# A change to a kernel

A Trainium2 kernel in raw Bass. Each change is traced through the code before it is run; then its result is given, and at the end why.

## The inputs

From the reference program:

~~~python
kernel_name = 'mk_xattn_ffn_d2_seqx_r8_2c94a7'
~~~

The reference program's inputs, by name, type and shape:

~~~text
x: float32 [32, 128, 128]
ctx_1024: float32 [32, 128, 128]
L0_xattn_Wq: float32 [128, 128]
L0_xattn_bq: float32 [128]
L0_xattn_Wk: float32 [128, 128]
L0_xattn_bk: float32 [128]
L0_xattn_Wv: float32 [128, 128]
L0_xattn_bv: float32 [128]
L0_xattn_Wo: float32 [128, 128]
L0_xattn_bo: float32 [128]
L0_ffn_clip_x: float32 [1]
L0_ffn_clip_down: float32 [1]
L0_ffn_w_gate: float32 [352, 128]
L0_ffn_w_up: float32 [352, 128]
L0_ffn_w_down: float32 [128, 352]
L1_xattn_Wq: float32 [128, 128]
L1_xattn_Wk: float32 [128, 128]
L1_xattn_Wv: float32 [128, 128]
L1_xattn_bv: float32 [128]
L1_xattn_Wo: float32 [128, 128]
L1_xattn_bo: float32 [128]
L1_ffn_gate_w: float32 [16, 128]
L1_ffn_expert_bias: float32 [16]
L1_ffn_w1: float32 [16, 128, 128]
L1_ffn_w2: float32 [16, 128, 128]
L1_ffn_w3: float32 [16, 128, 128]
L1_ffn_sw1: float32 [128, 128]
L1_ffn_sw2: float32 [128, 128]
L1_ffn_sw3: float32 [128, 128]
~~~

## The kernel

This version passes the check below. Parts that the changes do not touch are left out, as marked.

~~~python
from contextlib import ExitStack, contextmanager
import concourse.bass as bass
from concourse import mybir
F32 = mybir.dt.float32
F16 = mybir.dt.float16
BF16 = mybir.dt.bfloat16
ALU = mybir.AluOpType
ACT = mybir.ActivationFunctionType
AX = mybir.AxisListType
ABSMAX = bass.bass_isa.ReduceOp.absmax
P = 128
B = 32
S = 128
D = 128
H = 16
DK = D // H
HG = 4
NG = H // HG
CB = 4
CT = CB * S
NC = B // CB
NT = B * S
# ... lines 23 to 41 left out
def span(n, size):
    return slice(n * size, (n + 1) * size) if isinstance(n, int) else bass.ds(n * size, size)
def pipeline(eng, stages, peel=2):
    deepest = max(lag for lag, _ in stages)
    assert deepest <= peel and peel % 2 == 0
    for n in range(peel):
        for lag, stage in stages:
            if n >= lag:
                stage(n - lag, (n - lag) % 2)
    with every(eng, peel, NC, 2) as c:
        for u in range(2):
            for lag, stage in stages:
                stage(c + (u - lag) if u != lag else c, (u - lag) % 2)
    for n in range(NC, NC + deepest):
        for lag, stage in stages:
            if n - lag < NC:
                stage(n - lag, (n - lag) % 2)
def build(nc, x, ctxT, w, consts, outT):
    ds = bass.ds
    with ExitStack() as top:
# ... lines 62 to 65 left out
        X = sb("X", [P, B, D])
        XNT = sb("XNT", [P, NT])
        STATS = sb("STATS", [P, B, 6])
        MEAN = sb("MEAN", [P, B])
        RSTD = sb("RSTD", [P, B])
        tmpB = sb("tmpB", [P, 4, B])
# ... lines 72 to 87 left out
        QD = [half[:, n * 8192:(n + 1) * 8192].rearrange("p (g h t) -> p g h t", g=NG, h=HG) for n in (0, 1)]
        KD = [half[:, n * 8192:(n + 1) * 8192].rearrange("p (g h t) -> p g h t", g=NG, h=HG) for n in (2, 3)]
        QP = [half[:, 32768 + n * 2048:32768 + (n + 1) * 2048].rearrange("p (g t) -> p g t", g=NG) for n in (0, 1)]
        KP = [half[:, 36864 + n * 2048:36864 + (n + 1) * 2048].rearrange("p (g t) -> p g t", g=NG) for n in (0, 1)]
        bank = [top.enter_context(nc.psum_tensor(f"bank{n}", [P, 512], F32)) for n in range(8)]
# ... lines 93 to 127 left out
        def ln_transpose(tag, XN):
            normed, turned, kept = sem(f"normed_{tag}"), sem(f"turned_{tag}"), sem(f"xnt_kept_{tag}")
            FREE = 2
            with nc.Block() as block:
                @block.vector
                def _(dve):
                    with every(dve, 0, NC, 2) as c:
                        for u in range(2):
# ... lines 136 to 140 left out
                            ins.then_inc(normed, 1)
                @block.tensor
                def _(pe):
                    pe.sem_inc(turned, FREE)
                    with every(pe, 0, NC, 2) as c:
                        for u in range(2):
                            pe.wait_ge(normed, c + u + 1)
# ... lines 148 to 158 left out
        def projections(L, qk, vs):
            t = f"L{L}"
            with ExitStack() as own:
# ... lines 162 to 165 left out
                normed, turned, kept = sem(f"x_normed_{t}"), sem(f"x_turned_{t}"), sem(f"xnt_kept_{t}")
# ... lines 167 to 173 left out
                with nc.Block() as block:
                    @block.gpsimd
                    def _(pool):
                        def add_bias(n, u):
                            pool.wait_ge(normed, n + 1)
# ... lines 179 to 189 left out
                    def _(sp):
                        def load(n, u):
                            sp.wait_ge(v_mm, n + 1)
                            sp.dma_start(CX[:, u, :], ctxT[:, span(n, CT)]).then_inc(cx_in[u], 16)
                        def store(n, u):
                            sp.wait_ge(lo, n * 2 + (2 + 2 * FREE))
                            for part in range(4):
                                sp.dma_start(qk[part, :, span(n, CT)], HL[:, u, part, :]).then_inc(stored[u], 16)
                            sp.wait_ge(vc, n + (1 + FREE))
                            sp.dma_start(vs[:, span(n, CB * H * VW)], VS[:, u, :, :]).then_inc(stored[u], 16)
                        pipeline(sp, [(0, load), (2, store)])
                        for u in range(2):
                            sp.wait_ge(stored[u], 16 * NSTORE * (NC // 2 + 1))
                    @block.tensor
                    def _(pe):
                        def turn(n, u):
                            pe.wait_ge(normed, n + 1)
# ... lines 207 to 213 left out
                            pe.wait_ge(cx_in[u], (n - u) * 8 + 16)
                            nc.tensor.matmul(bank[4 * u + 1][:, :], WK[:, L, :], CX[:, u, :],
                                             start=True, stop=True).then_inc(k_mm, 1)
                            pe.wait_ge(vc, n + 1)
                            for j in range(CB):
                                ins = nc.tensor.matmul(bank[4 * u + 2][:, j * D:(j + 1) * D],
                                                       CX[:, u, j * S:(j + 1) * S], WV[:, L, :],
                                                       start=True, stop=True)
                            ins.then_inc(v_mm, 1)
                            pe.wait_ge(kept, n + (1 + FREE))
                            nc.tensor.matmul(bank[4 * u][:, :], WQ[:, L, :], XNT[:, span(n, CT)],
                                             start=True, stop=True).then_inc(q_mm, 1)
                        pe.sem_inc(v_mm, FREE)
                        pe.sem_inc(turned, FREE)
                        pipeline(pe, [(1, turn), (2, project)])
                    @block.scalar
                    def _(act):
                        def keep(n, u):
                            act.wait_ge(turned, n + (1 + FREE))
                            nc.scalar.copy(XNT[:, span(n, CT)], bank[4 * u + 3][:, :]).then_inc(kept, 1)
                        def halves(n, u):
                            act.wait_ge(stored[u], (n - u) * (16 * NSTORE // 2) + 16 * NSTORE)
                            act.wait_ge(k_mm, n + 1)
                            nc.scalar.activation(HL[:, u, 2, :], bank[4 * u + 1][:, :], ACT.Identity,
                                                 bias=bqk[:, L, 1:2]).then_inc(hi, 1)
                            act.wait_ge(v_mm, n + (1 + FREE))
                            nc.scalar.copy(VS[:, u, :, 0:DK],
                                           bank[4 * u + 2][:, :].rearrange("p (m d) -> p m d", d=DK)).then_inc(vc, 1)
                            act.wait_ge(q_mm, n + 1)
                            nc.scalar.activation(HL[:, u, 0, :], bank[4 * u][:, :], ACT.Identity,
                                                 bias=bqk[:, L, 0:1]).then_inc(hi, 1)
                        act.sem_inc(vc, FREE)
                        act.sem_inc(kept, FREE)
                        for u in range(2):
                            act.sem_inc(stored[u], 16 * NSTORE)
                        act.wait_ge(ones, 1)
                        pipeline(act, [(1, keep), (2, halves)])
                    @block.vector
                    def _(dve):
                        def normalise(n, u):
                            dve.wait_ge(turned, n + 1)
                            for j in range(CB):
                                b = span(n * CB + j, 1)
                                ins = nc.vector.tensor_scalar(XN[:, u, j, :], X[:, b, :], MEAN[:, b], RSTD[:, b],
                                                              ALU.subtract, ALU.mult)
                            ins.then_inc(normed, 1)
                        def lows(n, u):
                            for k, part in enumerate((1, 0)):
                                dve.wait_ge(hi, n * 2 + (k + 1))
                                nc.vector.scalar_tensor_tensor(
                                    HL[:, u, 2 * part + 1, :], bank[4 * u + part][:, :], bqk[:, L, part:part + 1],
                                    HL[:, u, 2 * part, :], ALU.add, ALU.subtract).then_inc(lo, 1)
                        dve.sem_inc(lo, 2 * FREE)
                        pipeline(dve, [(0, normalise), (2, lows)])
        def attention(L, qk, vs):
            t = f"L{L}"
            causal = L == 1
            with ExitStack() as own:
                def osb(name, shape, dt=F32):
                    return own.enter_context(nc.sbuf_tensor(f"{name}{L}", shape, dt))
                VR = osb("VR", [P, 2, CB, H, VW])
                M = osb("M", [P, 2, H])
                MT = osb("MT", [H, 2, S], F16)
                PT = osb("PT", [P, 4, HG * S])
                OT = osb("OT", [P, 2, HG * S])
                REC = osb("REC", [P, 2, H])
                OQ = osb("OQ", [P, 2, D])
                OF = osb("OF", [P, 2, S])
                max_in = [sem(f"maxima_operands_loaded{u}_{t}") for u in range(2)]
                prob_in = [sem(f"probs_operands_loaded{u}_{t}") for u in range(2)]
                s_mm, maxed = sem(f"scores_ready_{t}"), sem(f"maxima_taken_{t}")
                m_turned, m_kept = sem(f"maxima_turned_{t}"), sem(f"maxima_kept_{t}")
                m_in = [sem(f"maxima_row_loaded{u}_{t}") for u in range(2)]
                st_mm, exped = sem(f"scores_T_ready_{t}"), sem(f"probs_ready_{t}")
                pv = sem(f"pv_done_{t}")
                ot_kept, turned = sem(f"out_T_kept_{t}"), sem(f"out_turned_{t}")
                recd, normed = sem(f"denominators_inverted_{t}"), sem(f"out_normalised_{t}")
                of_turned, of_kept = sem(f"out_F_turned_{t}"), sem(f"out_F_kept_{t}")
                proj, added = sem(f"out_projected_{t}"), sem(f"residual_added_{t}")
                otz, hidden = sem(f"out_banks_zeroed_{t}"), sem(f"probs_hidden_{t}")
# ... lines 294 to 300 stand in the diff
                        step(s, s, False)
                    with every(eng, LO, HI, 8) as s0:
                        for u in range(8):
                            step(s0 + u if u else s0, (LO + u) % 8, True)
                    for s in range(HI, STEPS):
                        step(s, s % 8, False)
                def alive(s, loop, lag):
                    return loop or 0 <= s - lag < B
                def wait(eng, semaphore, s, loop, scale, offset):
                    if loop or scale * s + offset > 0:
                        eng.wait_ge(semaphore, s * scale + offset)
                with nc.Block() as block:
                    if causal:
                        @block.gpsimd
                        def _(pool):
                            def hide(s, r, loop, g):
                                probs = PT[:, g, :].rearrange("p (h t) -> p h t", h=HG)
                                wait(pool, exped, s, loop, NG, g + 1)
                                pool.sem_inc(taken, 1)
                                nc.gpsimd.affine_select(probs[:, :, 1:], probs[:, :, 1:], [[0, HG], [1, S - 1]],
                                                        ALU.is_gt, 0.0, base=1, channel_multiplier=-1)
                                nc.gpsimd.affine_select(probs[:, :, 0:1], probs[:, :, 0:1], [[0, HG], [0, 1]],
                                                        ALU.is_ge, 0.0, base=0,
# ... lines 324 to 331 stand in the diff
                        q_hi, q_lo, k_hi, k_lo = range(4)
                        def part_rows(n, c):
                            return qk[n].rearrange("(g r) t -> r g t", g=NG)[:, :, span(c, CT)]
                        def part_heads(n, c):
                            return qk[n].rearrange("(g h d) t -> h d g t", g=NG, h=HG)[:, :, :, span(c, CT)]
                        def maxima_loads(c, u):
                            loads = [(QP[u][0:R, :, :], part_rows(q_hi, c))]
                            for h in range(HG):
                                loads.append((KD[u][DK * h:DK * (h + 1), :, h, :], part_heads(k_hi, c)[h]))
                            return loads
                        def probs_loads(c, u):
                            loads = [(KP[u][R * n:R * (n + 1), :, :], part_rows(part, c))
                                     for n, part in enumerate((k_hi, k_lo, k_hi))]
                            for n, part in enumerate((q_hi, q_hi, q_lo)):
                                for h in range(HG):
                                    a = R * n + DK * h
                                    loads.append((QD[u][a:a + DK, :, h, :], part_heads(part, c)[h]))
                            return loads
                        def v_load(c, u):
                            return [(VR[:, u].rearrange("p b h v -> p (b h v)"), vs[:, span(c, CB * H * VW)])]
                        def issue(loads, semaphore):
                            for dst, src in loads:
                                sp.dma_start(dst, src).then_inc(semaphore, 16)
                        def store_maxima(s, r, loop):
                            u, tok = r // CB, slice(r % CB * S, (r % CB + 1) * S)
                            wait(sp, m_kept, s, loop, 1, 1)
# ... lines 358 to 384 stand in the diff
                            for u in (1, 0):
                                for i in range(CB):
                                    step(k if u else k + 1, i, u)
                        for i in range(CB):
                            step(NC - 1, i, 1, maxima=False, start=False)
                        store_maxima(B - 1, 7, False)
                    @block.tensor
                    def _(pe):
                        def scores(s, r, loop, g):
                            u, tok = r // CB, slice(r % CB * S, (r % CB + 1) * S)
                            if g == 0 and r % CB == 0:
                                wait(pe, max_in[u], s, loop, 2 * NMAX, 16 * NMAX - 2 * NMAX * r)
                            wait(pe, maxed, s, loop, NG, g - 1)
                            out = bank[g % 2][:, :]
                            if causal:
                                nc.tensor.matmul(out, identb, maskS, start=True, stop=False)
                            nc.tensor.matmul(out, QP[u][0:MROW, g, tok], KD[u][0:MROW, g, :, tok],
                                             start=not causal, stop=True).then_inc(s_mm, 1)
                        def scores_T(s, r, loop, g):
                            u, tok = r // CB, slice(r % CB * S, (r % CB + 1) * S)
                            if g == 0:
                                if r % CB == 0:
                                    wait(pe, prob_in[u], s, loop, 2 * NPROB, 16 * NPROB - 2 * NPROB * r)
                                wait(pe, m_in[r % 2], s, loop, 8, 16 - 8 * (r % 2))
                            wait(pe, exped, s, loop, NG, g - 1)
                            out = bank[2 + g % 2][:, :]
                            nc.tensor.matmul(out, KP[u][0:MROW + 1, g, tok], QD[u][0:MROW + 1, g, :, tok],
# ... lines 412 to 418 stand in the diff
                            if g == 0:
                                wait(pe, ot_kept, s, loop, 1, -1)
                            for h in range(HG):
                                ins = nc.tensor.matmul(bank[4 + r % 2][32 * h:32 * h + VW, g * S:(g + 1) * S],
                                                       VR[:, r // CB, r % CB, HG * g + h, :],
                                                       PT[:, g, h * S:(h + 1) * S], start=True, stop=True,
                                                       tile_position=(0, 32 * h))
# ... lines 426 to 433 stand in the diff
                                                          OT[:, r % 2, g * S:(g + 1) * S], identf[:, :])
                            ins.then_inc(turned, 1)
                        def turn_normed(s, r, loop):
                            wait(pe, normed, s, loop, 1, 1)
                            wait(pe, added, s, loop, 1, 0)
                            nc.tensor.transpose(bank[7][:, 0:S], OQ[:, r % 2, :], identf[:, :]).then_inc(of_turned, 1)
                        def project_out(s, r, loop):
                            wait(pe, of_kept, s, loop, 1, 1)
                            nc.tensor.matmul(bank[7][:, S:S + D], OF[:, r % 2, :], WO[:, L, :],
                                             start=True, stop=True).then_inc(proj, 1)
                        def step(s, r, loop):
                            def at(lag):
                                return s - lag if lag else s, (r - lag) % 8, loop
# ... lines 447 to 465 stand in the diff
                    def _(dve):
                        def normalise(s, r, loop):
                            wait(dve, turned, s, loop, 1, 1)
                            wait(dve, of_turned, s, loop, 1, -1)
                            out = bank[6][:, :].rearrange("p (h v) -> p h v", v=32)
                            nc.vector.reciprocal(REC[:, r % 2, :].unsqueeze(2), out[:, :, DK:DK + 1]).then_inc(recd, 1)
                            wait(dve, recd, s, loop, 1, 1)
                            nc.vector.tensor_tensor(OQ[:, r % 2, :].rearrange("p (h d) -> p h d", d=DK), out[:, :, 0:DK],
                                                    REC[:, r % 2, :].unsqueeze(2).to_broadcast([P, H, DK]),
                                                    ALU.mult).then_inc(normed, 1)
                        def maxima(s, r, loop, g):
                            if g == 0:
                                wait(dve, m_turned, s, loop, 1, -1)
                            wait(dve, s_mm, s, loop, NG, g + 1)
                            nc.vector.tensor_reduce(M[:, r % 2, HG * g:HG * (g + 1)],
                                                    bank[g % 2][:, :].rearrange("p (h t) -> p h t", t=S),
                                                    AX.X, ALU.max).then_inc(maxed, 1)
                        def residual(s, r, loop):
                            wait(dve, proj, s, loop, 1, 1)
                            xs = X[:, ds(s, 1), :].rearrange("p o d -> p (o d)") if loop else X[:, s, :]
                            st = STATS[:, ds(s, 1), :].rearrange("p o d -> p (o d)") if loop else STATS[:, s, :]
                            nc.vector.tensor_tensor(xs, bank[7][:, S:S + D], xs, ALU.add).then_inc(added, 1)
                            wait(dve, added, s, loop, 1, 1)
# ... lines 489 to 500 stand in the diff
                    @block.scalar
                    def _(act):
                        def probs(s, r, loop, g):
                            wait(act, st_mm, s, loop, NG, g + 1)
                            wait(act, pv, s, loop, NG, g - 3)
                            nc.scalar.activation(PT[:, g, :], bank[2 + g % 2][:, :], ACT.Exp,
                                                 scale=SCALE).then_inc(exped, 1)
                        def keep_maxima(s, r, loop):
                            wait(act, m_turned, s, loop, 1, 1)
                            wait(act, m_in[r % 2], s, loop, 8, -8 * (r % 2))
                            nc.scalar.mul(MT[:, r % 2, :], bank[6][0:H, 0:S], -1.0 / MSCALE).then_inc(m_kept, 1)
                        def keep_out_T(s, r, loop):
                            wait(act, pv, s, loop, NG, NG)
                            wait(act, turned, s, loop, 1, -1)
                            nc.scalar.copy(OT[:, r % 2, :], bank[4 + r % 2][:, :]).then_inc(ot_kept, 1)
                        def keep_out_F(s, r, loop):
                            wait(act, of_turned, s, loop, 1, 1)
                            wait(act, proj, s, loop, 1, -1)
                            nc.scalar.copy(OF[:, r % 2, :], bank[7][:, 0:S]).then_inc(of_kept, 1)
                        def step(s, r, loop):
# ... lines 521 to 535 stand in the diff
        SWX = sb("SWX", [P, 2 * NI])
        SACT = sb("SACT", [P, 2])
        INV = sb("INV", [P, 2])
        AMX = sb("AMX", [P, 2, 2])
        WGT = sb("WGT", [P, 2, INNER], BF16)
        WDT = sb("WDT", [P, NI, D], BF16)
        SDB = sb("SDB", [P, D])
        def ffn_weights():
            with ExitStack() as own:
                WR = own.enter_context(nc.sbuf_tensor("WR", [P, 2 * NI, D], F32))
                WDR = own.enter_context(nc.sbuf_tensor("WDR", [P, INNER], F32))
                clips = own.enter_context(nc.sbuf_tensor("clips", [P, 2], F32))
                ISW = own.enter_context(nc.sbuf_tensor("ISW", [P, 2 * NI + 1], F32))
                sd_diag = own.enter_context(nc.sbuf_tensor("sd_diag", [P, D], F32))
                ffn_in, clips_in, packed_in, x_in = (sem(f"{n}_loaded") for n in ("ffn_weights", "clips", "packed", "x"))
                expd, chain, quantised = sem("clips_exped"), sem("prep_chain"), sem("weights_quantised")
                turned, made, padded = sem("weights_turned"), sem("biases_made"), sem("short_tiles_padded")
                full = sum(rows == P for rows in ROWS)
                ffn = []
                for k, name in enumerate(("w_gate", "w_up")):
                    ffn.append((WR[:, NI * k:NI * k + full, :],
                                w[name][0:P * full, :].rearrange("(i p) d -> p i d", p=P)))
                    ffn.append((WR[0:ROWS[-1], NI * k + full, :], w[name][P * full:INNER, :]))
                ffn.append((WDR[:, :], w["w_down"]))
                packed_loads = [(packed[:, :], consts["packed"]), (packedb[:, :], consts["packedb"]),
                                (bor[:, :, :], w["bo"])]
                with nc.Block() as block:
                    @block.sync
                    def _(sp):
                        for n in range(NC):
                            sp.dma_start(X[:, CB * n:CB * (n + 1), :],
                                         x[CB * n:CB * (n + 1)].rearrange("b s d -> s b d")).then_inc(x_in, 16)
                    @block.gpsimd
                    def _(pool):
                        for k in range(2):
                            nc.gpsimd.memset(WR[ROWS[-1]:P, NI * k + NI - 1, :], 0.0).then_inc(padded, 1)
                        nc.gpsimd.memset(HBUF[ROWS[-1]:P, NI - 1, :], 0.0).then_inc(padded, 1)
                        pool.wait_ge(padded, 3)
                        nc.gpsimd.memset(ARENA[:, 0:ZEROED], 0.0)
                    @block.vector
                    def _(dve):
                        count = [0]
                        def link(ins):
                            count[0] += 1
                            ins.then_inc(chain, 1)
                            dve.wait_ge(chain, count[0])
                        nc.vector.memset(onesf[:, :], 1.0).then_inc(made, 1)
                        dve.wait_ge(ffn_in, 16 * len(ffn))
                        dve.wait_ge(padded, 2)
                        nc.vector.tensor_reduce(SW[:, 0:2 * NI], WR[:, :, :], AX.X, ALU.max, apply_absolute_value=True)
                        link(nc.vector.tensor_reduce(SW[:, 2 * NI:], WDR[:, :], AX.X, ALU.max, apply_absolute_value=True))
                        link(nc.vector.tensor_scalar(SW[:, :], SW[:, :], 1.0 / QMAX, None, ALU.mult))
                        link(nc.vector.reciprocal(ISW[:, :], SW[:, :]))
                        for k in range(2 * NI):
                            m = WR[0:ROWS[k % NI], k, :]
                            nc.vector.tensor_scalar(m, m, ISW[0:ROWS[k % NI], k:k + 1], MAGIC, ALU.mult, ALU.add)
                        link(nc.vector.tensor_scalar(WDR[:, :], WDR[:, :], ISW[:, 2 * NI:], MAGIC, ALU.mult, ALU.add))
                        nc.vector.tensor_scalar(WR[:, :, :], WR[:, :, :], MAGIC, QMAX, ALU.subtract,
                                                ALU.min).then_inc(quantised, 1)
                        nc.vector.tensor_scalar(WDR[:, :], WDR[:, :], MAGIC, QMAX, ALU.subtract,
                                                ALU.min).then_inc(quantised, 1)
                        dve.wait_ge(packed_in, 16 * len(packed_loads))
                        nc.vector.tensor_scalar(sd_diag[:, :], identf, SW[:, 2 * NI:], None, ALU.mult).then_inc(made, 1)
                        for L in range(2):
                            nc.vector.tensor_scalar(BVW[:, L, :], identf, 0.0, bvc[:, L:L + 1],
                                                    ALU.mult, ALU.add).then_inc(made, 1)
                        dve.wait_ge(x_in, 16 * NC)
                        for b in range(B):
                            nc.vector.bn_stats(STATS[:, b, :], X[:, b, :])
                        dve.wait_ge(expd, 1)
                        link(nc.vector.tensor_scalar(SIG[:, :], SIG[:, :], 1.0, None, ALU.add))
                        link(nc.vector.reciprocal(SIG[:, :], SIG[:, :]))
                    @block.scalar
                    def _(act):
                        for dst, src in ffn:
                            act.dma_start(dst, src).then_inc(ffn_in, 16)
                        for dst, src in packed_loads:
                            act.dma_start(dst, src).then_inc(packed_in, 16)
                        for n, name in enumerate(("clip_x", "clip_down")):
                            act.dma_start(clips[:, n:n + 1], w[name].partition_broadcast(P)).then_inc(clips_in, 16)
# ... lines 616 to 667 left out
        def normalise_and_amax(XN):
            chain, maxed, reduced, scaled = sem("x_normed"), sem("x_amax_part"), sem("x_amax_all"), sem("x_scale")
            STEP = 16
            with nc.Block() as block:
                @block.vector
                def _(dve):
                    with every(dve, 0, B, STEP) as b0:
# ... lines 675 to 679 left out
                    dve.wait_ge(chain, B // STEP)
# ... lines 681 to 836 left out
        def router(gscr):
            with ExitStack() as own:
# ... lines 839 to 842 left out
                T8 = osb("T8", [P, B, 8])
                RAW, BI, GT_, EQ, SC, SC2 = (osb(n, [P, B, E]) for n in ("RAW", "BI", "GTR", "EQ", "SC", "SC2"))
                CNT = osb("CNT", [P, B])
# ... lines 846 to 852 left out
                with nc.Block() as block:
                    @block.sync
                    def _(sp):
                        sp.dma_start(GW[:, :], w["gate_w"]).then_inc(gw_in, 16)
                        sp.dma_start(EB[:, :], w["expert_bias"].partition_broadcast(P)).then_inc(gw_in, 16)
                        for n, (a, b) in enumerate((("w1", "sw1"), ("w3", "sw3"), ("w2", "sw2"))):
                            dst = w_raw[:, n * n_w:(n + 1) * n_w].rearrange("p (e i) -> p e i", i=D)
                            sp.dma_start(dst[:, 0:E, :], w[a]).then_inc(w_in, 16)
                            sp.dma_start(dst[:, E, :], w[b]).then_inc(w_in, 16)
                        sp.wait_ge(g_kept, 1)
                        to = gscr.rearrange("e (T n k) -> n e T k", T=4, n=8)
                        for n in range(8):
                            sp.dma_start(to[n], GTT[E * n:E * (n + 1), :, :]).then_inc(g_out, 16)
                        sp.wait_ge(g_out, 16 * 8)
# ... lines 867 to 873 left out
                    def _(pe):
# ... lines 875 to 879 left out
                        for b in range(B):
# ... lines 881 to 902 left out
                    def _(dve):
# ... lines 904 to 908 left out
                        full = [P, B, E]
# ... lines 910 to 914 left out
                        for b in range(B):
# ... lines 916 to 941 left out
        def experts(gscr):
# ... lines 943 to 945 left out
            with ExitStack() as own:
# ... lines 947 to 962 left out
                def passes(eng, stages):
                    def one(c, first=False):
                        for j in range(ITEMS):
                            for lag, stage in stages:
                                if not first or j >= lag:
                                    stage(c, j - lag)
# ... lines 969 to 971 left out
                    for j in range(max(lag for lag, _ in stages)):
                        for lag, stage in stages:
                            if j < lag:
                                stage(NC, j - lag)
                def chunk(c, j):
                    return c + j // EN if j // EN else c
                with nc.Block() as block:
                    @block.sync
                    def _(sp):
                        def load(c, u):
                            tok = slice((c + u) * CT, (c + u + 1) * CT) if isinstance(c, int) else ds((c + u) * CT, CT)
                            sp.dma_start(G[u], gscr[:, tok].partition_broadcast(P)).then_inc(g_in[u], 16)
                        for u in range(2):
                            load(0, u)
                        with every(sp, 2, NC, 2) as c:
                            for u in range(2):
                                sp.wait_ge(hid, (c + (u - 1)) * EN + FREE)
# ... lines 989 to 1035 left out
                    def _(act):
# ... lines 1037 to 1048 left out
                        def make_hi(c, j):
# ... lines 1050 to 1053 left out
                            if j % EN == 4 and not (isinstance(c, int) and c == 0 and j == 4):
# ... lines 1055 to 1081 left out
        vs = [nc.dram_tensor(f"v_scratch{L}", [P, B * H * VW], F32, kind="Internal").ap() for L in range(2)]
# ... lines 1083 to 1099 left out
def kernel(**inputs):
# ... lines 1101 to 1136 left out
    return np.ascontiguousarray(r.results[0]["outT"].T).reshape(B, S, D)
~~~

## The check

Each version is built for the chip and then run in the instruction-level simulator with its race detector on. The run must end, and the outputs must be finite and agree with the reference within bounds. A version can fail by a data race, a semaphore race, a deadlock, NaN or inf, wrong values, a read of memory that it has not written, or a refusal by the build. The simulator fills memory that was never written with NaN and refuses most reads of bytes that still belong to an earlier tile.

## Change 1, to the kernel above

~~~diff
--- before.py
+++ after.py
@@ -294,7 +294,7 @@
                 taken = sem(f"probs_taken_{t}")
                 NMAX = 1 + HG
                 NPROB = 3 + 3 * HG + 1
-                STEPS = B + 5
+                STEPS = B + 6
                 LO, HI = 6, 30
                 def steps(eng, step):
                     for s in range(LO):
@@ -324,8 +324,8 @@
                                                         channel_multiplier=-1).then_inc(hidden, 1)
                             def step(s, r, loop):
                                 for g in range(NG):
-                                    if alive(s, loop, 2):
-                                        hide(s - 2, (r - 2) % 8, loop, g)
+                                    if alive(s, loop, 3):
+                                        hide(s - 3, (r - 3) % 8, loop, g)
                             steps(pool, step)
                     @block.sync
                     def _(sp):
@@ -358,27 +358,25 @@
                             sp.dma_start(QD[u][MROW:MROW + 1, :, :, tok].rearrange("p g h t -> p (g h) t"),
                                          MT[:, r % 2, :]).then_inc(m_in[r % 2], 16)
                         def step(k, i, u, maxima=True, start=True, finish=True):
+                            if i or not isinstance(k, int) or k:
+                                s, r = k * CB + (i - 1), (u * CB + i - 1) % 8
+                                store_maxima(s, r, not isinstance(k, int))
                             if maxima:
                                 if i == 0:
                                     sp.wait_ge(s_mm, k * (CB * NG))
                                 issue(maxima_loads(k + 1, 1 - u)[:2] if i == 0 else maxima_loads(k + 1, 1 - u)[i + 1:i + 2],
                                       max_in[1 - u])
-                            if i or not isinstance(k, int) or k:
-                                s, r = k * CB + (i - 1), (u * CB + i - 1) % 8
-                                store_maxima(s, r, not isinstance(k, int))
-                            if i < 2 and finish:
-                                issue(probs_loads(k, u)[8 + 4 * i:12 + 4 * i], prob_in[u])
-                            if i >= 2 and start:
-                                if i == 2:
-                                    sp.wait_ge(st_mm, k * (CB * NG))
-                                issue(probs_loads(k + 1, 1 - u)[4 * (i - 2):4 * (i - 1)], prob_in[1 - u])
+                            if i < 3 and finish:
+                                issue(probs_loads(k, u)[4 * i + 4:4 * i + 8], prob_in[u])
                             if i == 3 and start:
+                                sp.wait_ge(st_mm, k * (CB * NG))
+                                issue(probs_loads(k + 1, 1 - u)[0:4], prob_in[1 - u])
                                 sp.wait_ge(pv, k * (CB * NG))
                                 issue(v_load(k + 1, 1 - u), prob_in[1 - u])
                         issue(maxima_loads(0, 0), max_in[0])
                         issue(probs_loads(0, 0) + v_load(0, 0), prob_in[0])
                         issue(maxima_loads(1, 1), max_in[1])
-                        issue(probs_loads(1, 1)[:8] + v_load(1, 1), prob_in[1])
+                        issue(probs_loads(1, 1)[:4] + v_load(1, 1), prob_in[1])
                         for i in range(CB):
                             step(0, i, 0, maxima=False, start=False, finish=False)
                         with every(sp, 1, NC - 1, 2) as k:
@@ -412,7 +410,8 @@
                                              start=True, stop=True).then_inc(st_mm, 1)
                         def turn_maxima(s, r, loop):
                             wait(pe, maxed, s, loop, NG, NG)
-                            wait(pe, normed, s, loop, 1, -2)
+                            wait(pe, m_kept, s, loop, 1, 0)
+                            wait(pe, normed, s, loop, 1, -3)
                             nc.tensor.transpose(bank[6][0:H, 0:S], M[:, r % 2, :], identf[:, :]).then_inc(m_turned, 1)
                         def product_v(s, r, loop, g):
                             wait(pe, hidden if causal else exped, s, loop, NG, g + 1)
@@ -426,8 +425,8 @@
                             ins.then_inc(pv, 1)
                         def turn_out(s, r, loop):
                             wait(pe, ot_kept, s, loop, 1, 1)
-                            if loop or s + 2 < B:
-                                pe.wait_ge(m_kept, s + 3)
+                            if loop or s + 3 < B:
+                                pe.wait_ge(m_kept, s + 4)
                             wait(pe, normed, s, loop, 1, 0)
                             for g in range(NG):
                                 ins = nc.tensor.transpose(bank[6][:, g * S:(g + 1) * S],
@@ -447,19 +446,19 @@
                             for g in range(NG):
                                 if alive(s, loop, 0):
                                     scores(*at(0), g)
-                                if alive(s, loop, 2):
-                                    scores_T(*at(2), g)
+                                if alive(s, loop, 3):
+                                    scores_T(*at(3), g)
                                 if g == 1 and alive(s, loop, 1):
                                     turn_maxima(*at(1))
-                                if g == 0 and alive(s, loop, 5):
-                                    project_out(*at(5))
-                                if g == 3 and alive(s, loop, 4):
-                                    turn_normed(*at(4))
-                                lag = 3 if g < 2 else 2
+                                if g == 0 and alive(s, loop, 6):
+                                    project_out(*at(6))
+                                if g == 3 and alive(s, loop, 5):
+                                    turn_normed(*at(5))
+                                lag = 4 if g < 2 else 3
                                 if alive(s, loop, lag):
                                     product_v(*at(lag), (g + 2) % NG)
-                            if alive(s, loop, 3):
-                                turn_out(*at(3))
+                            if alive(s, loop, 4):
+                                turn_out(*at(4))
                         pe.wait_ge(otz, 2)
                         steps(pe, step)
                     @block.vector
@@ -489,12 +488,12 @@
                             nc.vector.bn_stats(st, xs)
                         def step(s, r, loop):
                             for g in range(NG):
-                                if g == 0 and alive(s, loop, 4):
-                                    normalise(s - 4, (r - 4) % 8, loop)
+                                if g == 0 and alive(s, loop, 5):
+                                    normalise(s - 5, (r - 5) % 8, loop)
                                 if alive(s, loop, 0):
                                     maxima(s, r, loop, g)
-                                if g == 0 and alive(s, loop, 5):
-                                    residual(s - 5, (r - 5) % 8, loop)
+                                if g == 0 and alive(s, loop, 6):
+                                    residual(s - 6, (r - 6) % 8, loop)
                         for n in (4, 5):
                             nc.vector.memset(bank[n][:, :], 0.0).then_inc(otz, 1)
                         steps(dve, step)
@@ -521,15 +520,15 @@
                             def at(lag):
                                 return s - lag if lag else s, (r - lag) % 8, loop
                             for g in range(NG):
-                                if alive(s, loop, 2):
-                                    probs(*at(2), g)
+                                if alive(s, loop, 3):
+                                    probs(*at(3), g)
                                 if g == 1:
                                     if alive(s, loop, 1):
                                         keep_maxima(*at(1))
-                                    if alive(s, loop, 3):
-                                        keep_out_T(*at(3))
-                            if alive(s, loop, 4):
-                                keep_out_F(*at(4))
+                                    if alive(s, loop, 4):
+                                        keep_out_T(*at(4))
+                            if alive(s, loop, 5):
+                                keep_out_F(*at(5))
                         steps(act, step)
         SIG = sb("SIG", [P, 2])
         SW = sb("SW", [P, 2 * NI + 1])
~~~

### Trace

**Step 1. The diff, hunk by hunk.**
- `STEPS` goes from `B + 5` = 37 to `B + 6` = 38. `LO, HI = 6, 30` stay.
- Pool: `hide` moves from lag 2 to lag 3 (PT, `exped`, `hidden`).
- SP: `store_maxima` moves ahead of the maxima loads. Probs loads are re-split: `[0:4]` at i=3 after `st_mm`, `[4:16]` over i=0..2. The prologue loads `[:4]` of chunk 1.
- PE `turn_maxima`: a new wait on `m_kept`, and the `normed` offset goes from -2 to -3 (bank 6).
- PE `turn_out`: `m_kept` wait becomes `s + 4`.
- PE step: scores_T lag 3, project_out 6, turn_normed 5, product_v 4/3, turn_out 4.
- DVE: normalise lag 5, residual lag 6.
- ACT: probs lag 3, keep_out_T 4, keep_out_F 5; keep_maxima stays at 1.

**Step 2. Are the loop bounds right for lag 6?** The unrolled loop starts at s=6, so `residual(s - 6)` gets token 0. The loop covers 6..29 in three trips of 8, and r = (6+u)%8 matches s%8. The tail runs 30..37; at s=37 residual gets token 31. At s=32 `alive` drops scores. Every token passes every stage once.

**Step 3. Bank 6, shared by turn_maxima and turn_out.** In iteration s, PE runs `turn_maxima(s-1)` at g=1 and `turn_out(s-4)` at the end. Can turn_maxima overwrite what DVE still reads? The last turn_out before it was token s-5; the wait `normed, s, loop, 1, -3` with token s-1 demands normed >= s-4, so tokens 0..s-5 are normalised. At s=5 that is normed >= 1, token 0, whose turn_out was in iteration 4. At s=6 it is 2, tokens 0 and 1. Exact.

Can it overwrite maxima that ACT still reads? Formerly scores_T(s-2) in the same iteration waited `m_in` for that token, which implied its keep_maxima. That implication is gone at lag 3, and in iterations 2 and 3 no turn_out helps. The new `wait(pe, m_kept, s, loop, 1, 0)` demands m_kept >= s-1, tokens 0..s-2. That replaces it.

turn_out(s-4) waits m_kept >= s, so turn_maxima(s-1) has been copied. In the tail, iteration 32 has turn_out(28): 28+3 < 32 holds and the wait is 32, the final count. Iteration 33 skips it, since no new maxima exist.

**Step 4. Do M and MT survive with two slots?** maxima(s,0) waits m_turned >= s-1, so M of token s-2 is transposed. keep_maxima(t) waits `m_in[r % 2]` >= 8t - 8(r%2): for t=5, 32, the stores of tokens 1 and 3. Both waits are independent of the scores_T lag.

**Step 5. The split of the probs loads.** `probs_loads` has 3 + 12 = 15 entries; with v, NPROB = 3+12+1 = 16. Start gives 0..3; finish gives 4..7, 8..11, 12..14. That is 15 with no gap or overlap, plus v, hence 256 per chunk. scores_T of s=4 waits 32*4 + 256 - 128 = 256; s=8 waits 256 on slot 0 plus 256, i.e. 512. Chunk 1 gets `[:4]` and v in the prologue and the rest in step(1, 0..2). Chunk 7 gets its start in step(6,3,0) and its finish in the last peeled steps. Counts agree.

**Step 6. Do loads overwrite operands still being read?** Start of chunk k+1 into slot 1-u follows `sp.wait_ge(st_mm, k * 16)`: scores_T of tokens up to 4k-1, chunk k-1, is done. The finish loads are issued later by the same SP stream, so that wait covers them too. KP (entries 0..2) lies after the same wait. VR follows `pv >= 16k`. QP/KD loads at i=0 still follow `s_mm >= 16k`, and the later pieces come after it. The `st_mm` wait also implies that the earlier `prob_in` count was observed before new increments, so no two chunks share the count in flight.

The row write of `store_maxima(t)` into `QD[u][MROW]` replaces token t-8's row. m_kept(t) comes from ACT, which already ran probs(t-2,1) in the same iteration, behind `st_mm` for that token. The old row was consumed long before.

**Step 7. Can SP deadlock now that it stores first and waits later?** step(k,3) stores token 4k+2 (m_kept >= 4k+3, ACT iteration 4k+3), issues its maxima load, then waits st_mm 16k (PE iteration 4k+2) and pv 16k. That last product is `product_v(4k-1, 3)`, at lag 4 in PE iteration 4k+3, g=1. Before it PE needs scores_T(4k,0) and (4k,1): all 16 loads of chunk k, the last issued in step(k,2), and m_in of token 4k, stored in step(k,1). It also needs turn_maxima(4k+2), needing m_kept >= 4k+2. None depends on what SP does after the wait.

With k=1: step(1,2) stores token 5 after m_kept 6 (iteration 6), then sends entries 12..14; scores_T(4) is in iteration 7. Next, scores(8) in iteration 8 needs the chunk 2 maxima load of step(1,3), which needs only m_kept 7. step(2,0) stores token 7, wanted by scores_T(7) in iteration 10. No cycle.

**Step 8. Cycles among PE, DVE and ACT.** turn_maxima(s-1) needs normalise(s-5), first in DVE iteration s. It needs turn_out(s-5) from PE iteration s-1, which needs keep_out_T(s-5) and m_kept >= s-1, both ACT iteration s-1 at g=1. project_out(s-6) at g=0 needs keep_out_F(s-6), the end of ACT iteration s-1, which needs turn_normed(s-6) in PE iteration s-1 at g=3. residual(s-6) is behind maxima(s,0), which needs turn_maxima(s-2) from PE iteration s-1 and scores(s,0), issued before project_out. turn_normed(s-5) needs added >= s-5, i.e. residual(s-6), released at g=0. All edges point backward.

**Step 9. Remaining buffers.** PT[g]: probs(t,g) waits pv >= 4t+g-3, i.e. product_v(t-1,g), at PE iterations t+2 or early t+3; ACT is in t+3. For the causal layer product_v waits `hidden`, and hide runs at lag 3 with probs. Banks 4/5: product_v(t,0) waits ot_kept >= t-1, so token t-2 was copied. OT, OF and OQ carry their own waits (`turned`, `proj`, `of_turned`, each t-1). Bank 7 is guarded by `added` and `of_kept`; those stages moved together. How the left-out `every` lowers offsets such as s0+u-6 is unseen; the offset is at least 0.

**Step 10. Weighing.** No fault was found. The stage after the maxima moves uniformly by one, and the lost implication from scores_T is restored. The riskiest access is the transpose in turn_maxima into bank 6 while ACT may still read the previous maxima; `wait(pe, m_kept, s, loop, 1, 0)` closes it. The forecast is that the version passes, the residual doubt lying in a missed implicit order.

Verdict before the run: it passes the check (chance of passing: 88 in 100).

### Result

The version passed the check.

## Why change 1 passed

A near version failed with a data race:

~~~text
PsumBankConflict: PSUM bank conflict (core 0): PE WRITE(bank6) and the earlier Activation READ(bank6) both use PSUM bank 6, partitions 0-31, and nothing orders them: the earlier instruction is Activation instruction #52 and engine PE is only synchronized with Activation instructions through #51.
Prior Instruction I-2608 : ACT Activation wait:S[maxima_turned_L0]>=1 out=[dt.float16@MT0_set:[[256, 16], [1, 128]]] in=[dt.float32@bank6_set:[[512, 16], [1, 128]], 0, -0.0009765625, 0] func=ActivationFunctionType.Identity  update:S[maxima_kept_L0]++1
[cut]
~~~

From that version to this one:

~~~diff
--- before.py
+++ after.py
@@ -411,4 +411,5 @@
                         def turn_maxima(s, r, loop):
                             wait(pe, maxed, s, loop, NG, NG)
+                            wait(pe, m_kept, s, loop, 1, 0)
                             wait(pe, normed, s, loop, 1, -3)
                             nc.tensor.transpose(bank[6][0:H, 0:S], M[:, r % 2, :], identf[:, :]).then_inc(m_turned, 1)
~~~

The easiest place to break is bank 6. `turn_maxima` of token s-1 writes it while ACT's `keep_maxima` of token s-2 may still read it.

Before the change, `scores_T(*at(2), g)` at g == 0 came first on PE. Its wait on `m_in` for token s-2 implied that token's store, and so its copy out of bank 6. Moving `scores_T` to lag 3 removes that implication. `wait(pe, maxed, ...)` shows only that DVE finished, and the `normed` wait is zero or less before iteration 5. `turn_out` first waits on `m_kept` at the end of iteration 4. Tokens 1 and 2, written in iterations 2 and 3, are therefore exposed. In iteration 4 `scores_T` of token 1 comes first and waits on `exped` for 3 and then 4, and ACT runs those `probs` after `keep_maxima` of token 2.

The added `wait(pe, m_kept, s, loop, 1, 0)` demands that every earlier token's maxima are copied. The near version differs by that line alone. Its message names the ACT read waiting on `maxima_turned_L0` >= 1, which is `keep_maxima` of token 0. The PE write is cut from the message and is likely `turn_maxima` of token 1. From iteration 5 on, the `m_kept` wait in the previous iteration's `turn_out` already covers the access.

The rule is in the message, and the Trainium skill's PSUM page agrees: two engines must not access one bank and quadrant unordered.

On a chip. No chip run of this version is shown, and a pass in the simulator leaves that open.

The trace in hindsight. Step 3 decided the forecast: it found that `scores_T` had supplied the order through `m_in`, and that the new `m_kept` wait demands s-1 copies in iteration s. The near version's message confirms it. Step 3 names iterations 2 and 3 as unhelped, and these are the exposed ones. In iteration 4 `turn_out` of token 0 also comes after `turn_maxima` of token 3, but the `exped` waits of `scores_T` of token 1 supply the order there.

The recounts hold: 15 probs loads plus v make 16, `scores_T` of tokens 4 and 8 waits for 256 and 512, and the tail's last `m_kept` wait is 32. Step 9 left the lowering in `every` unseen; the pass settles that doubt for the simulator only.

To carry over. When a pipeline stage is moved one step later, list which waits of that stage also ordered other instructions on the same engine, and check the first iterations, where later stages do not yet supply the order.
